# A change to a kernel

A Trainium2 kernel in raw Bass. Each change is traced through the code before it is run; then its result is given, and at the end why.

## The inputs

The reference program's inputs, by name, type and shape:

~~~text
x: float32 [128, 128, 256]
ctx_1024: float32 [128, 128, 256]
L0_xattn_wq_w: float32 [256, 256]
L0_xattn_wq_b: float32 [256]
L0_xattn_wk_w: float32 [256, 256]
L0_xattn_wk_b: float32 [256]
L0_xattn_wv_w: float32 [256, 256]
L0_xattn_wv_b: float32 [256]
L0_xattn_wo_w: float32 [256, 256]
L0_xattn_wo_b: float32 [256]
L0_ffn_gate_w: float32 [256, 16]
L0_ffn_gate_b: float32 [16]
L0_ffn_shared_wg: float32 [256, 128]
L0_ffn_shared_wu: float32 [256, 128]
L0_ffn_shared_wd: float32 [128, 256]
L0_ffn_experts_wg: float32 [16, 256, 128]
L0_ffn_experts_wu: float32 [16, 256, 128]
L0_ffn_experts_wd: float32 [16, 128, 256]
~~~

## The kernel

This version passes the check below. Parts that the changes do not touch are left out, as marked.

~~~python
import concourse.bass as bass
from concourse import mybir
import math
from contextlib import ExitStack
fp32 = mybir.dt.float32
fp16 = mybir.dt.float16
bf16 = mybir.dt.bfloat16
u32 = mybir.dt.uint32
i32 = mybir.dt.int32
ALU = mybir.AluOpType
ACT = mybir.ActivationFunctionType
AX = mybir.AxisListType
P = 128
# ... lines 14 to 17 left out
class Batch:
    def __init__(self, turn, offset, batches, unroll=2):
        self.turn, self.offset, self.batches, self.unroll = turn, offset, batches, unroll
        self.number = turn * unroll + offset
        self.slot = offset % 2
        self.slot4 = offset % 4
        self.slot8 = offset % 8
    def before(self, n):
        return Batch(self.turn, self.offset - n, self.batches, self.unroll)
    def exists(self):
        return not isinstance(self.number, int) or 0 <= self.number < self.batches
def after(engine, signal, batch, each=1, nth=None):
    if batch.exists():
        nth = each if nth is None else nth
        engine.wait_ge(signal, batch.turn * (batch.unroll * each) + batch.offset * each + nth)
def landed(engine, signals, batch, each=16):
# ... lines 34 to 37 left out
def after_up_to(engine, signal, batch, each=1):
# ... lines 39 to 42 left out
def quad_of(batch):
    return Batch(batch.turn, batch.offset // 4, batch.batches // 4, batch.unroll // 4)
# ... lines 45 to 48 left out
def of_pair(pair, j):
    return Batch(pair.turn, 2 * pair.offset + j, 2 * pair.batches, 2 * pair.unroll)
# ... lines 51 to 55 left out
def xattn_moe_kernel(nc, x, ctx_t, wq_t, wq_b, wk_t, wk_b, wv_t, wv_b, wo_t, wo_b,
                     gate_w, gate_b, shared_gu, shared_d, experts_gu, experts_d, out):
    TOKENS, D = x.shape
    BATCHES = TOKENS // P
    E = gate_w.shape[1]
    I = shared_d.shape[0]
    DC = D // P
    HC = 4
    PARTS = 2
    SPLIT = 96
    FIRST = (0, SPLIT)
    COUNT = (SPLIT, BATCHES - SPLIT)
# ... lines 68 to 75 left out
    assert all(n % TURN == 0 for n in PART_TILES) and SPLIT % 4 == 0
# ... lines 77 to 83 left out
    QUAD = 4 * P
    LEAD = 8
    SLOTS = H // 2
    PAIRS = BATCHES // 2
    DRAIN = BATCHES + LEAD
# ... lines 89 to 95 stand in the diff
        for i in range(DRAIN + EARLY // 2):
            step(Batch(0, i, BATCHES, 8))
            if i >= DRAIN:
                for n in range(2 * (i - DRAIN), 2 * (i - DRAIN) + 2):
                    tile_step(Batch(0, n, TILES, TURN))
    def for_experts_and_last(tile_step, last_step):
        taken = 0
        for n in range(EARLY, TILES + LAG + 1):
            tile_step(Batch(0, n, TILES, TURN))
            due = max(0, n + 1 - LAST0) * (SPLIT // 2 - HELD) // (TILES + LAG + 1 - LAST0)
            for q in range(taken, due):
                last_step(Batch(0, q, PAIRS, 4))
            taken = due
        for q in range(taken, PAIRS + 4):
            last_step(Batch(0, q, PAIRS, 4))
# ... lines 111 to 113 left out
    halves_dram = nc.dram_tensor("halves", [2, 4, 3, P, QUAD], fp16).ap()
    with ExitStack() as stack:
        def sb(name, shape, dt=fp32):
            return stack.enter_context(nc.sbuf_tensor(name, shape, dt))
        def pb(name, shape, dt=fp32):
            return stack.enter_context(nc.psum_tensor(name, shape, dt))
        def sem(name):
            return stack.enter_context(nc.semaphore(name))
        wq_sb = sb("wq_sb", [P, DC, D])
        wk_sb = sb("wk_sb", [P, DC, D])
        wv_sb = sb("wv_sb", [P, DC, D])
        wo_sb = sb("wo_sb", [P, DC, D])
        router_sb = sb("router_sb", [P, DC, E])
        gu_sb = sb("gu_sb", [P, DC, 2 * I])
        sd_sb = sb("sd_sb", [P, D])
        eg_sb = sb("eg_sb", [P, E, DC, 2 * I])
        ed_sb = sb("ed_sb", [P, E, D])
        qk_bias = sb("qk_bias", [P, 4])
        wo_b_row = sb("wo_b_row", [1, D])
        gate_b_row = sb("gate_b_row", [1, E])
        bv_col = sb("bv_col", [P, DC])
        bv_rep = sb("bv_rep", [P, DC, P])
# ... lines 136 to 144 left out
        ident = sb("ident", [P, P])
        ident_bf = sb("ident_bf", [P, P], bf16)
        earlier = sb("earlier", [P, P], bf16)
        pick = sb("pick", [P, HC, P], bf16)
        minus_half = sb("minus_half", [P, 1])
        region_start = sb("region_start", [P, PARTS, E])
        slot_all = sb("slot_all", [P, BATCHES, TOP_K])
        expert_all = sb("expert_all", [P, BATCHES, TOP_K])
        kept = sb("kept", [P, BATCHES, 5])
        gate_all = kept[:, :, 0:TOP_K]
# ... lines 155 to 160 stand in the diff
        x_res = [sb(f"x_res{n}", [P, D]) for n in range(8)]
        xn = two("xn", [P, D])
        c_t = two("c_t", [P, DC, QUAD])
        xn_t = two("xn_t", [P, DC, QUAD])
        qk_hi = [sb(f"qk_hi{n}", [P, QUAD], fp16) for n in range(4)]
        qk_lo = [sb(f"qk_lo{n}", [P, QUAD], fp16) for n in range(4)]
        q_room, k_room = two("q_room", [P, SLOTS * QUAD // 2]), two("k_room", [P, SLOTS * QUAD // 2])
        q_t = [room[:].bitcast(fp16).rearrange("p (j t) -> p j t", j=SLOTS) for room in q_room]
        k_t = [room[:].bitcast(fp16).rearrange("p (j t) -> p j t", j=SLOTS) for room in k_room]
# ... lines 170 to 181 left out
        o_t = two("o_t", [P, DC, P])
        x1 = two("x1", [P, D])
        xn2 = [sb(f"xn2_{n}", [P, WIDE]) for n in range(4)]
        xn2_t = two("xn2_t", [P, DC, P])
# ... lines 186 to 210 left out
        gate_sum = sb("gate_sum", [P, BATCHES])
        def carved(room, first, n, shape=(P, D)):
            width = math.prod(shape[1:])
            tiles = [room[:, first + k * width:first + (k + 1) * width] for k in range(n)]
            return tiles if len(shape) == 2 else [a.rearrange("p (c t) -> p c t", c=shape[1]) for a in tiles]
        xe = x_sb
        xe_t = [room[:, :, 2 * P:3 * P] for room in xn_t]
        te, ge = ([room[:, n, 3 * P:3 * P + I] for room in xn_t] for n in range(2))
        he_t = carved(k_room[0], 0, 2, (P, I))
        now_gu = carved(probs[0][:].rearrange("p r c t -> p (r c t)"), 0, 4, (P, DC, 2 * I))
        now_d = carved(v_room, 10 * D, 6)
        ye = carved(probs[1][:].rearrange("p r c t -> p (r c t)"), 0, 8)
        tsh, gsh, hsh_t = (carved(v_room, 4 * n * I, 2, (P, 2 * I)) for n in range(3))
        pair = (P, 2, D)
        y_back = [two_rows for room in q_room for two_rows in carved(room, 0, 2, (P, 2, TOP_K * D))]
        xn3, part = carved(k_room[1], 0, 2, pair), carved(k_room[1], 4 * D, 2, pair)
        total = carved(v_room, 12 * I, 2, pair)
        x1_back = [half for room in c_t for half in carved(room[:].rearrange("p c t -> p (c t)"), 0, 2, pair)]
        xn3_t = [room[:, :, 0:2 * P] for room in xn_t]
# ... lines 230 to 236 stand in the diff
        ps_wo = b6[:, 0:D]
        ps_ot = b6[:, D:2 * D].rearrange("p (c t) -> p c t", c=DC)
        ps_xn = b7[:, 0:D].rearrange("p (c t) -> p c t", c=DC)
        ps_x2 = b7[:, D:2 * D].rearrange("p (c t) -> p c t", c=DC)
        ps_rank = b7[:, 0:E]
        ps_router = b7[:, E:2 * E]
        ps_mt = ps_s[:, 3, :].bitcast(bf16)[:, 0:P]
# ... lines 244 to 252 stand in the diff
        ps_repeated = [b4[:, 0:TC[0] * P], b7[:, 3 * P:3 * P + TC[1] * P]]
        wk_in, wq_in, wv_in, w_in, w_in2 = (sem(n) for n in ("wk_in", "wq_in", "wv_in", "w_in", "w_in2"))
        consts, setup_v, setup_p, setup_pe, setup_done = (
            sem(n) for n in ("consts", "setup_v", "setup_p", "setup_pe", "setup_done"))
# ... lines 257 to 260 left out
        halves_out = [sem(f"halves_out{n}") for n in range(4)]
# ... lines 262 to 264 left out
        names = """stats1_done mv1_done ve1_done rstd1_done xn_done x_res_done
            xn_turned xnt_kept proj_made hi_done lo_done v_made v_done
# ... lines 267 to 274 left out
            centred_done xn3_done both_done xn3_turned xn3_kept gsh_made tsh_done gsh_done hsh_done
            shared_made part_done part2_done
            total_done""".split()
        S = {n: sem(n) for n in names}
# ... lines 279 to 283 left out
        block = stack.enter_context(nc.Block())
# ... lines 285 to 293 left out
            return list(values)
        @block.sync
        def _(sp):
# ... lines 297 to 302 stand in the diff
                             ).then_inc(c_in[q.slot], 16)
# ... lines 304 to 328 stand in the diff
                                 ).then_inc(qk_in[kind][q.slot], 16)
            def fill(n, first, last):
                for e in range(first, last):
                    sp.dma_start(xs_dram[n][e * REGION[n]:e * REGION[n] + P, :], zeros[:]).then_inc(zeroed, 16)
            def load_expert(e):
                if e == 0:
                    sp.dma_start(gu_sb[:], chunked(shared_gu)).then_inc(w_in2, 16)
                    sp.dma_start(sd_sb[:], shared_d).then_inc(w_in2, 16)
                sp.dma_start(eg_sb[:, e], chunked(experts_gu[e])).then_inc(w_in2, 16)
# ... lines 338 to 347 stand in the diff
                if 0 <= i.number - 7 < FILLS:
                    sp.wait_ge(consts, 3)
                    fill(0, E * (i.number - 7) // FILLS, E * (i.number - 6) // FILLS)
                if i.number >= 32 and i.number % 4 == 0 and (i.number - 32) // 4 < E:
                    fill(1, (i.number - 32) // 4, (i.number - 32) // 4 + 1)
                    load_expert((i.number - 32) // 4)
# ... lines 354 to 361 stand in the diff
                    for n in range(len(xe)):
                        load_tile(Batch(0, n, TILES, TURN))
            first_rows = []
# ... lines 365 to 378 left out
            def tile_step(i):
# ... lines 380 to 382 left out
                if i.number == LAST0 - 8:
                    for n in range(2):
                        sp.wait_ge(x1_out[n], BATCHES // 2 * 16)
                    for n in range(2):
                        load_x1(Batch(0, n, PAIRS, 4))
            def load_y(q):
# ... lines 389 to 393 left out
                sp.dma_start(y_back[q.slot4],
                             ys_dram[bass.ds(q.number * (4 * P), 4 * P), :].rearrange("(j p k) d -> p j (k d)", j=2, k=TOP_K)
                             ).then_inc(y_in[q.slot4], 16)
            def load_x1(q):
                after(sp, S["both_done"], q.before(4))
                sp.dma_start(x1_back[q.slot4], pair_rows(x1_dram, q)).then_inc(x1_in[q.slot4], 16)
            def last_step(i):
# ... lines 401 to 405 left out
                if o.exists():
                    after(sp, S["total_done"], o)
                    sp.dma_start(pair_rows(out, o), total[o.slot]).then_inc(total_out[o.slot], 16)
# ... lines 409 to 413 left out
        def _(pool):
# ... lines 415 to 418 left out
            g.memset(minus_half[:], -0.5).then_inc(consts, 1)
# ... lines 420 to 431 left out
            m.then_inc(consts, 1)
            pool.wait_ge(consts, 2)
            def stand(b, k):
                after(pool, stood[k], b.before(1))
                g.tensor_tensor(spare_pool[k][:], minus_half[:], minus_half[:], ALU.add).then_inc(stood[k], 1)
# ... lines 437 to 447 left out
            def scatter(b, k):
                g.indirect_dma_start(
                    xs_dram[part_of(b)][:, :], bass.IndirectOffsetOnAxis(ap=slot_int[b.slot4][:, k:k + 1], axis=0),
                    xn2[b.slot4][:], None).then_inc(sent[k], 16)
# ... lines 452 to 471 left out
            g.memset(ones_e[:], 1.0).then_inc(consts, 1)
            def step(i):
                n, r, w, k, q = i.before(-1), i.before(5), i.before(LEAD + 2), i.before(LEAD + 4), i.before(LEAD + 5)
# ... lines 475 to 479 left out
                if r.exists():
                    if isinstance(i.number, int) and r.number == 0:
# ... lines 482 to 484 left out
                    g.tensor_tensor(x_res[r.slot8][:], x_sb[r.slot8][:, 0:D], attn_bias[:],
                                    ALU.add).then_inc(S["x_res_done"], 1)
                if n.exists():
                    norm_pow(n, ve1, mv1, S["ve1_done"], S["xn_done"], S["rstd1_done"])
# ... lines 489 to 498 left out
            def tile_step(i):
                d = i.before(LAG)
                if d.exists():
                    after(pool, S["dest_done"], four_of(d))
                    after(pool, S["ye_done"], d)
                    g.indirect_dma_start(
                        ys_dram[:, :], bass.IndirectOffsetOnAxis(
                            ap=dest[four_of(d).slot4][:, d.slot4:d.slot4 + 1], axis=0),
# ... lines 507 to 509 left out
            for_attention(step, tile_step)
            for_experts_and_last(tile_step, last_step)
        @block.scalar
        def _(act):
# ... lines 514 to 522 stand in the diff
                    after(act, S["pv_made"], s.before(2))
                    a.activation(probs[s.slot][:, pair:pair + 2, :, :],
                                 ps_s[:, pair:pair + 2, :].rearrange("p r (c t) -> p r c t", c=HC),
                                 ACT.Exp, scale=DH ** -0.5).then_inc(S["probs_done"], 1)
                if w.exists():
                    after(act, S["ot_made"], w)
                    after(act, S["wo_made"], w.before(2))
                    copy(o_t[w.slot][:], ps_ot).then_inc(S["ot_kept"], 1)
                if o.exists():
                    after(act, S["pv_made"], o)
                    after(act, S["o_turned"], o.before(2))
                    copy(o_un[o.slot][:], ps_pv).then_inc(S["pv_kept"], 1)
                if s.exists():
                    after(act, S["max_turned"], s)
                    after(act, S["shifted_made"], s.before(2), 4)
                    copy(max_t[s.slot][:], ps_mt).then_inc(S["max_kept"], 1)
                if p.exists():
# ... lines 540 to 542 left out
                    copy(xn2_t[p.slot][:], ps_x2).then_inc(S["x2_kept"], 1)
                if i.exists():
                    after(act, S["xn_turned"], i)
                    after(act, S["x2_turned"], p)
                    after(act, S["proj_made"], Batch(i.turn, 4 * (i.offset // 4) - 5, BATCHES, i.unroll))
                    copy(xn_t[(i.offset // 4) % 2][:, :, i.slot4 * P:(i.slot4 + 1) * P], ps_xn).then_inc(S["xnt_kept"], 1)
                if s.exists():
                    exps(0)
                if s.exists():
                    exps(2)
                if p.exists():
                    after(act, S["topv_done"], p)
# ... lines 555 to 569 stand in the diff
                    after(act, S["pv_made"], b.before(8))
                    copy(v_sb[b.slot8][:, :, 0:DH], ps_v.rearrange("p (h w) -> p h w", h=H)
                         ).then_inc(S["v_done"], 1)
                if w.exists():
# ... lines 574 to 577 left out
            def tile_step(i):
                t, d = i.before(1), i.before(LAG)
                if d.exists():
                    after(act, S["ye_made"], d)
                    landed(act, ye_out, d.before(8))
                    copy(ye[d.slot8], pe_y).then_inc(S["ye_done"], 1)
                if i.exists():
                    after(act, S["xe_turned"], i)
                    after(act, S["ge_made"], i.before(2))
                    copy(xe_t[i.slot][:], pe_xe[i.slot]).then_inc(S["xe_kept"], 1)
                if t.exists():
                    after(act, S["ge_made"], t)
                    after(act, S["ge_done"], t.before(2))
                    a.activation(te[t.slot][:], pe_gu[t.slot][:, 0:P], ACT.Tanh, scale=0.5
                                 ).then_inc(S["te_done"], 1)
            def last_step(i):
# ... lines 594 to 596 left out
                if i.exists():
                    landed(act, x1_in, i)
                    after(act, S["xn3_turned"], i.before(2))
                    for j in range(2):
                        b = of_pair(i, j)
                        m = a.activation(xn3[i.slot][:, j, :], x1_back[i.slot4][:, j, :], ACT.Identity,
                                         bias=of_batch(b, 2), scale=of_batch(b, 3))
                    m.then_inc(S["xn3_done"], 1)
                    after(act, S["part_done"], i.before(4))
                    for j in range(2):
                        b = of_pair(i, j)
                        m = a.activation(both[b.slot8][:], x1_back[i.slot4][:, j, :], ACT.Identity,
                                         bias=of_batch(b, 2), scale=of_batch(b, 4))
                    m.then_inc(S["both_done"], 1)
# ... lines 611 to 622 stand in the diff
        def _(dve):
            v = nc.vector
            def stand(slot):
                v.memset(spare_dve[slot][:], 0.0)
            dve.wait_ge(consts, 1)
# ... lines 628 to 631 left out
            v.tensor_scalar(ident[:], col_iota[:], row_iota[:, 0:1], None, ALU.is_equal)
# ... lines 633 to 635 left out
            def turn_biases():
                dve.wait_ge(consts, 2)
                dve.wait_ge(w_in, 16 * 5)
                v.tensor_copy(bv_rep[:], bv_col[:, :].unsqueeze(2).to_broadcast([P, DC, P])).then_inc(setup_p, 1)
            def keep_biases():
                dve.wait_ge(setup_pe, 1)
                v.tensor_copy(attn_bias[:], b6[:, 0:D])
                v.tensor_copy(gate_bias[:], b6[:, D:D + E]).then_inc(setup_done, 1)
# ... lines 644 to 652 left out
            def normalise(b, source, target, mv, ready, done):
                after(dve, ready, b)
                v.tensor_scalar(target[b.offset % len(target)][:, 0:D], source[b.offset % len(source)][:, 0:D], mv[b.slot][:, 0:1],
                                mv[b.slot][:, 2:3], ALU.subtract, ALU.mult).then_inc(done, 1)
            def normalise_x(b):
                after(dve, S["xn_turned"], b.before(2))
                normalise(b, x_sb, xn, mv1, S["rstd1_done"], S["xn_done"])
            first_batch = Batch(0, 0, BATCHES)
            landed(dve, x_in, first_batch)
            v.bn_stats(stats1[0][:], x_sb[0][:, 0:D]).then_inc(S["stats1_done"], 1)
            moments(first_batch, stats1, mv1, "stats1_done", "mv1_done", "xn_done")
            with_eps(first_batch, mv1, ve1, "mv1_done", "ve1_done", "rstd1_done")
            dve.wait_ge(setup_v, 2)
            for c in range(HC):
                v.tensor_scalar(pick[:, c, :], row_mod4[:, 0:1].to_broadcast([P, P]), float(c),
# ... lines 668 to 674 stand in the diff
                    after(dve, S["max_lo_done"], s.before(2))
                    v.tensor_reduce(neg_max[s.slot][:, pair:pair + 2, :],
                                    ps_s[:, pair:pair + 2, :].rearrange("p r (c t) -> p r c t", c=HC),
                                    axis=AX.X, op=ALU.max, negate=True).then_inc(S["max_taken"], 1)
# ... lines 679 to 689 left out
                if w.exists():
                    after(dve, S["wo_made"], w)
                    after(dve, S["x_res_done"], w)
# ... lines 693 to 701 left out
                if n.exists():
                    moments(n, stats1, mv1, "stats1_done", "mv1_done", "xn_done")
# ... lines 704 to 753 left out
                if k.exists():
# ... lines 755 to 758 left out
                    v.tensor_copy(slot_int[k.slot4][:], slot_all[:, bass.ds(k.number, 1), :].rearrange("p a b -> p (a b)")
# ... lines 760 to 768 left out
                if p.exists():
# ... lines 770 to 775 left out
                                    expert_all[:, bass.ds(p.number, 1), :].rearrange("p a b -> p (a b)").unsqueeze(2).to_broadcast([P, TOP_K, E]),
                                    ALU.is_equal).then_inc(S["chosen_done"], 1)
                    after(dve, S["chosen_done"], p)
# ... lines 779 to 789 stand in the diff
                if 0 <= 3 * (i.number - BATCHES - 4) <= DIGITS + 3:
                    for n in range(3):
                        turn_step(0, 3 * (i.number - BATCHES - 4) + n)
            def table_step(g, n):
                along = lambda t: t.unsqueeze(2).to_broadcast([P, TC[g], E])
                across = lambda t: t.unsqueeze(1).to_broadcast([P, TC[g], E])
                if n == 0:
                    dve.wait_ge(S["counted"], g + 1)
                    dve.wait_ge(consts, 3)
# ... lines 799 to 802 left out
                elif n == 1:
                    m = v.tensor_scalar_add(count_int[g][:], rows_of[g][:], float(P - 1))
                elif n == 2:
                    m = v.tensor_scalar(tiles_int[g][:], count_int[g][:], P.bit_length() - 1, None, ALU.logical_shift_right)
                elif n == 3:
                    m = v.tensor_copy(tiles[g][:], tiles_int[g][:])
                elif n == 4:
                    m = v.tensor_tensor_scan(tiles_end[g][:], ones_e[:], tiles[g][:], 0.0, ALU.mult, ALU.add)
                elif n == 5:
# ... lines 812 to 814 left out
                elif n == 6:
                    m = v.scalar_tensor_tensor(back[g][:], tiles[g][:], float(P), rows_of[g][:], ALU.mult, ALU.subtract)
                elif n == 7:
# ... lines 818 to 820 left out
                elif n == 8:
                    m = v.tensor_scalar(tile_iota[g][:], tile_iota[g][:], last_tile[g][:, 0:1], None, ALU.min)
                elif n == 9:
                    m = v.tensor_tensor(per_tile[g][:, 0], across(tiles_end[g][:]), along(tile_iota[g][:]), ALU.is_le)
                elif n == 10:
                    v.tensor_tensor(per_tile[g][:, 1], per_tile[g][:, 0], across(tiles[g][:]), ALU.mult)
                    m = v.tensor_tensor(per_tile[g][:, 2], across(final[g][:]), along(tile_iota[g][:]), ALU.is_equal)
                elif n == 11:
# ... lines 829 to 874 left out
            def finish_kept(n):
                if n == 0:
                    dve.wait_ge(S["norm_kept"], BATCHES)
                    v.scalar_tensor_tensor(kept[:, :, 2], kept[:, :, 2], -1.0, kept[:, :, 3], ALU.mult, ALU.mult)
                    v.tensor_scalar_add(kept[:, :, 4], kept[:, :, 3], 1.0).then_inc(S["norm_ready"], 1)
                if n == 1:
                    dve.wait_ge(S["gate_exp"], BATCHES)
# ... lines 882 to 933 left out
            def tile_step(i):
# ... lines 935 to 937 left out
                if i.slot4 == 0 and i.exists():
# ... lines 939 to 941 left out
                if i.slot4 == 0 and i.exists():
                    place_rows(i)
                if t.exists():
                    after(dve, S["te_done"], t)
                    v.scalar_tensor_tensor(ge[t.slot][:], te[t.slot][:], 1.0, pe_gu[t.slot][:, 0:I],
                                           ALU.add, ALU.mult).then_inc(S["ge_done"], 1)
                if i.slot4 == 0 and i.exists():
                    set_rows(i)
                if t.exists():
                    after(dve, S["ge_done"], t)
                    after(dve, S["ye_made"], t.before(2))
                    v.scalar_tensor_tensor(he_t[t.slot][:], ge[t.slot][:], 0.5, pe_gu[t.slot][:, I:2 * I],
# ... lines 954 to 960 left out
            def last_step(i):
                t, d = i.before(1), i.before(2)
                if d.exists():
                    after(dve, S["both_done"], d)
                    after(dve, S["total_done"], d.before(2))
                    landed(dve, y_in, d)
                    for j in range(2):
                        b = of_pair(d, j)
                        m = v.scalar_tensor_tensor(part[d.slot][:, j, :], y_back[d.slot4][:, j, 0:D], of_batch(b, 0), both[b.slot8][:],
                                                   ALU.mult, ALU.add)
                    m.then_inc(S["part_done"], 1)
# ... lines 972 to 978 stand in the diff
                    for j in range(2):
                        b = of_pair(d, j)
                        m = v.scalar_tensor_tensor(part[d.slot][:, j, :], y_back[d.slot4][:, j, D:2 * D], of_batch(b, 1),
                                                   part[d.slot][:, j, :], ALU.mult, ALU.add)
                    m.then_inc(S["part2_done"], 1)
# ... lines 984 to 996 stand in the diff
            for_experts_and_last(tile_step, last_step)
        @block.tensor
        def _(pe):
            t = nc.tensor
            t_ = nc.tensor.transpose
            def mm(dst, left, right, first=True, last=True, shared=False):
                return t.matmul(dst, left, right, start=first, stop=last, skip_group_check=shared)
            pe.wait_ge(setup_v, 2)
            def make_biases():
                pe.wait_ge(w_in, 16 * 5)
                pe.wait_ge(setup_p, 1)
                for c in range(DC):
                    mm(b6[:, 0:D], bv_rep[:, c, :], wo_sb[:, c, :], c == 0, False)
# ... lines 1010 to 1016 stand in the diff
                    q = quad_of(s).slot
                    return q_t[q][g, 2 * c + r // 2, tokens], k_t[q][g, 2 * c + r // 2, tokens]
                def scores(pair):
                    after(pe, S["probs_done"], s.before(1), 2, pair // 2 + 1)
                    for c in range(HC):
                        for r in (pair, pair + 1):
                            q, k = halves(r, c)
# ... lines 1024 to 1029 stand in the diff
                    scores(0)
                    scores(2)
                if w.exists():
                    after(pe, S["o_done"], w)
                    after(pe, S["x1_done"], w.before(1))
                    for c in range(DC):
                        m = t.transpose(ps_ot[:, c, :], o_sb[w.slot][:, c * P:(c + 1) * P], ident[:])
                    m.then_inc(S["ot_made"], 1)
                if o.exists():
                    after(pe, S["probs_done"], o, 2)
                    after_up_to(pe, S["v_done"], i.before(4))
                    for c in range(HC):
                        for r in range(4):
                            g = slice(32 * r, 32 * r + 32)
                            m = mm(ps_pv[g, c, :], v_sb[o.slot8][:, 4 * c + r, :], probs[o.slot][:, r, c, :])
                    m.then_inc(S["pv_made"], 1)
                if w.exists():
                    after(pe, S["ot_kept"], w)
                    for c in range(DC):
                        m = mm(ps_wo, o_t[w.slot][:, c, :], wo_sb[:, c, :], c == 0, c == DC - 1)
# ... lines 1050 to 1054 left out
                if i.exists():
                    after(pe, S["xn_done"], i)
                    for c in range(DC):
                        m = t.transpose(ps_xn[:, c, :], xn[i.slot][:, c * P:(c + 1) * P], ident[:])
                    m.then_inc(S["xn_turned"], 1)
                if p.exists():
                    after(pe, S["xn2_done"], p)
                    for c in range(DC):
                        m = t.transpose(ps_x2[:, c, :], xn2[p.slot4][:, c * P:(c + 1) * P], ident[:])
# ... lines 1064 to 1068 left out
                if o.exists():
                    after(pe, S["pv_kept"], o)
                    for c in range(HC):
                        m = t.transpose(b5[:, c * P:(c + 1) * P], o_un[o.slot][:, c, :], ident[:])
                    m.then_inc(S["o_turned"], 1)
                if s.exists():
                    after(pe, S["max_kept"], s)
                    for c in range(HC):
                        for r in range(4):
                            q, key_rows = halves(r, c)
                            mm(ps_s[:, r, c * P:(c + 1) * P], key_rows, q, c == 0, False, True)
                    for c in range(HC):
                        for r in range(4):
                            g = slice(32 * r, 32 * r + 32)
                            m = mm(ps_s[:, r, c * P:(c + 1) * P], pick[g, c, :], max_t[s.slot][g, :],
# ... lines 1084 to 1086 left out
                if k.exists():
# ... lines 1088 to 1091 left out
                    mm(ps_rank, earlier[:], chosen_bf[k.slot][:], True, False)
                    mm(ps_rank, ones_bf[:], seen[part_of(k)][:], False, True).then_inc(S["rank_made"], 1)
                    if k.number == SPLIT + 1:
                        mm(ps_count, ones_bf[:], seen[0][:]).then_inc(S["counted"], 1)
                if p.exists():
                    after(pe, S["x2_kept"], p)
                    after(pe, S["xnt_kept"], i)
# ... lines 1099 to 1118 stand in the diff
                    make_biases()
                    pe.wait_ge(wv_in, 16)
                if b.exists():
                    after_first(pe, (S["o_done"], o), (S["v_done"], b.before(1)))
                    for c in range(DC):
                        m = mm(ps_v, c_t[quad_of(b).slot][:, c, b.slot4 * P:(b.slot4 + 1) * P], wv_sb[:, c, :],
                               c == 0, c == DC - 1)
                    m.then_inc(S["v_made"], 1)
                if i.number == BATCHES + 3:
                    pe.wait_ge(S["lo_done"], BATCHES)
                    turn_tables(0)
                if i.number == BATCHES + 5:
                    spread_repeated(0)
            def turn_tables(g):
                pe.wait_ge(S["table"], g * TABLE_STEPS + COLUMN_STEPS)
                for c in range(TC[g]):
                    m = mm(ps_rows[g][:, c * P:(c + 1) * P], table_col[g][:, 1, c:c + 1], ident[:])
                m.then_inc(S["tables_turned"], 1)
                spread_table(g, 0, ps_experts[g])
            def spread_table(g, n, table):
                for c in range(TC[g]):
                    m = mm(table[:, c * P:(c + 1) * P], table_col[g][:, n, c:c + 1].to_broadcast([P, P]), ident[:])
# ... lines 1141 to 1145 left out
            def tile_step(i):
                t, d = i.before(1), i.before(LAG)
                if i.number == 0:
                    pe.wait_ge(w_in2, (2 * E + 2) * 16)
                    pe.wait_ge(S["probs_done"], 2 * BATCHES)
                if i.number == EARLY:
                    pe.wait_ge(S["seen_done"], BATCHES)
                    pe.wait_ge(S["rank_done"], BATCHES)
                    pe.wait_ge(S["biased_done"], BATCHES)
                    mm(ps_count, ones_bf[:], seen[1][:]).then_inc(S["counted"], 1)
# ... lines 1156 to 1159 left out
                if d.exists():
                    after(pe, S["he_done"], d)
                    after(pe, S["ye_done"], d.before(1))
                    mm(pe_y, he_t[d.slot][:], now_d[d.number % 6]).then_inc(S["ye_made"], 1)
                if i.exists():
                    landed(pe, xe_in, i)
                    after(pe, S["xe_kept"], i.before(2))
                    for c in range(DC):
                        m = t_(pe_xe[i.slot][:, c, :], xe[i.slot8][:, c * P:(c + 1) * P], ident[:])
                    m.then_inc(S["xe_turned"], 1)
                if t.exists():
# ... lines 1171 to 1173 left out
                    for n in range(2):
                        for c in range(DC):
                            m = mm(pe_gu[t.slot][:, n * P:(n + 1) * P], now_gu[t.slot4][:, c, n * I:(n + 1) * I],
                                   xe_t[t.slot][:, c, :], c == 0, c == DC - 1)
                    m.then_inc(S["ge_made"], 1)
            def last_step(i):
                t, d = i.before(1), i.before(2)
                if i.number == 0:
                    for name in ("lo_done", "o_done", "v_done", "ot_kept", "x1_done"):
                        pe.wait_ge(S[name], BATCHES)
# ... lines 1184 to 1207 stand in the diff
def kernel(**inputs):
    import numpy as np
    import concourse.bacc as bacc
# ... lines 1211 to 1215 left out
    D = x.shape[-1]
# ... lines 1217 to 1219 left out
    arrays = {
# ... lines 1221 to 1223 left out
        "wv_t": turned("L0_xattn_wv_w"), "wv_b": np.ascontiguousarray(a["L0_xattn_wv_b"].reshape(-1, P).T),
# ... lines 1225 to 1233 left out
    operands = [nc.dram_tensor(name, value.shape, fp32, kind="ExternalInput").ap() for name, value in arrays.items()]
    out = nc.dram_tensor("out", (x.shape[0] * x.shape[1], D), fp32, kind="ExternalOutput").ap()
# ... lines 1236 to 1238 left out
~~~

## The check

Each version is built for the chip and then run in the instruction-level simulator with its race detector on. The run must end, and the outputs must be finite and agree with the reference within bounds. A version can fail by a data race, a semaphore race, a deadlock, NaN or inf, wrong values, a read of memory that it has not written, or a refusal by the build. The simulator fills memory that was never written with NaN and refuses most reads of bytes that still belong to an earlier tile.

## Change 1, to the kernel above

~~~diff
--- before.py
+++ after.py
@@ -89,7 +89,12 @@
     EARLY = 10
     LAST0 = PART_TILES[0] + LAG + 3
     HELD = 2
+    TAIL0 = SPLIT // 2 - HELD + 2
     WIDE = D + 2
+    def projections_at(i):
+        if i.number < 6:
+            return [Batch(0, n, BATCHES, 8) for n in {2: (0,), 3: (1, 2, 3)}.get(i.number, ())]
+        return [i.before(2)] if i.before(2).exists() else []
     def part_of(batch):
         return int(batch.number >= SPLIT)
     def for_attention(step, tile_step):
@@ -155,6 +160,7 @@
         seen = [sb(f"seen{n}", [P, E], bf16) for n in range(PARTS)]
         def two(name, shape, dt=fp32):
             return [sb(f"{name}{n}", shape, dt) for n in range(2)]
+        spare_act = sb("spare_act", [P, 1])
         spare_pool, spare_dve = two("spare_pool", [P, 1]), two("spare_dve", [P, 1])
         x_all = sb("x_all", [P, 8, WIDE])
         x_sb = [x_all[:, n, :] for n in range(8)]
@@ -230,7 +236,8 @@
         both = x_res
         ps_s = pb("ps_s", [P, 4, 512])
         b4, b5, b6, b7 = (pb(f"b{n}", [P, 512]) for n in (4, 5, 6, 7))
-        ps_proj = b4[:, :]
+        def ps_proj(job):
+            return ps_s[:, job.slot4, :] if job.number < 4 else b4[:, :]
         ps_pv = b5[:, :].rearrange("p (c t) -> p c t", c=HC)
         ps_o = b5[:, :].rearrange("p (c r w) -> p c r w", c=HC, r=4)
         ps_v = b5[:, 0:D]
@@ -244,9 +251,16 @@
         pe_xe = [ps_s[:, n, 0:D].rearrange("p (c t) -> p c t", c=DC) for n in range(2)]
         pe_gu = [ps_s[:, 2 + n, 0:2 * P] for n in range(2)]
         pe_y = b4[:, 0:D]
-        pe_sh = b5[:, :]
-        pe_gsh = b6[:, :]
-        pe_xn3 = b7[:, :].rearrange("p (c t) -> p c t", c=DC)
+        def paired(q, bank, second):
+            return second if q.number >= TAIL0 and q.number % 2 else bank[:, :]
+        def pe_sh(q):
+            return paired(q, b5, ps_s[:, 0, :])
+        def pe_gsh(q):
+            return paired(q, b6, ps_s[:, 1, :])
+        def pe_xn3(q):
+            return paired(q, b7, ps_s[:, 2, :]).rearrange("p (c t) -> p c t", c=DC)
+        def room_of(q):
+            return q.before(1) if q.number < TAIL0 else q.before(2)
         ps_count = b7[:, 2 * E:3 * E]
         ps_rows = [b4[0:1, 0:TC[0] * P], b7[0:1, 0:TC[1] * P]]
         ps_experts = [b4[:, 2 * P:2 * P + TC[0] * P], b7[:, 2 * P:2 * P + TC[1] * P]]
@@ -297,6 +311,10 @@
             chunked = lambda w: w.rearrange("(c p) n -> p c n", p=P)
             def load_x(n):
                 sp.dma_start(x_sb[n.slot8][:, 0:D], rows(x, n)).then_inc(x_in[n.slot8], 16)
+            def load_x_when_free(n):
+                after(sp, S["x_res_done"], n.before(8))
+                after(sp, S["xn_done"], n.before(8))
+                load_x(n)
             def load_ctx(q):
                 tokens = bass.ds(q.number * QUAD, QUAD)
                 sp.dma_start(c_t[q.slot][:], ctx_t[:, tokens].rearrange("(c p) t -> p c t", p=P)
@@ -304,25 +322,27 @@
             load_x(Batch(0, 0, BATCHES))
             sp.dma_start(wk_sb[:], chunked(wk_t)).then_inc(wk_in, 16)
             load_ctx(Batch(0, 0, BATCHES // 4))
-            for b in (1, 2):
+            for b in (1, 2, 3):
                 load_x(Batch(0, b, BATCHES))
             sp.dma_start(qk_bias[:, 0:2], wk_b).then_inc(wk_in, 16)
-            sp.dma_start(wv_sb[:], chunked(wv_t)).then_inc(wv_in, 16)
             sp.dma_start(wq_sb[:], chunked(wq_t)).then_inc(wq_in, 16)
             sp.dma_start(qk_bias[:, 2:4], wq_b).then_inc(wq_in, 16)
+            sp.dma_start(wv_sb[:], chunked(wv_t)).then_inc(wv_in, 16)
             for dst, src in ((bv_col[:], wv_b), (wo_sb[:], chunked(wo_t)), (wo_b_row[:], wo_b), (gate_b_row[:], gate_b),
                              (router_sb[:], chunked(gate_w))):
                 sp.dma_start(dst, src).then_inc(w_in, 16)
-            def keep_halves(job):
+            def write_halves(job):
                 kind, q = job.slot4, quad_of(job)
-                room, stacked, group = halves_dram[q.slot, kind], (k_t, q_t)[kind // 2][q.slot], 64 * (kind % 2)
+                room = halves_dram[q.slot, kind]
                 after(sp, S["lo_done"], job)
-                writes = ((0, qk_hi), (1, qk_lo), (2, qk_hi))[:3 if kind < 2 else 2]
-                for block, half in writes:
+                for block, half in ((0, qk_hi), (1, qk_lo), (2, qk_hi))[:3 if kind < 2 else 2]:
                     if kind == 0 and block == 2:
                         after(sp, S["shifted_made"], job.before(5), 4)
                     sp.dma_start(room[block], half[kind][:]).then_inc(halves_out[kind], 16)
-                after(sp, halves_out[kind], q, 16 * len(writes))
+            def read_halves(job):
+                kind, q = job.slot4, quad_of(job)
+                room, stacked, group = halves_dram[q.slot, kind], (k_t, q_t)[kind // 2][q.slot], 64 * (kind % 2)
+                after(sp, halves_out[kind], q, 48 if kind < 2 else 32)
                 for n, block in enumerate((0, 1) if kind < 2 else (0, 0)):
                     sp.dma_start(stacked[group + 32 * n:group + 32 * n + 32],
                                  room[block:block + 2].rearrange("a (d j) t -> (a d) j t", j=SLOTS)
@@ -338,10 +358,8 @@
                 sp.dma_start(ed_sb[:, e], experts_d[e]).then_inc(w_in2, 16)
             def step(i):
                 job, w, n = i.before(3), i.before(LEAD + 2), i.before(-3)
-                if n.exists():
-                    after(sp, S["x_res_done"], n.before(8))
-                    after(sp, S["xn_done"], n.before(8))
-                    load_x(n)
+                if n.exists() and n.number not in (3, 8):
+                    load_x_when_free(n)
                 if i.slot4 == 3 and i.before(-1).exists():
                     after(sp, S["v_made"], i.before(4))
                     load_ctx(quad_of(i.before(-1)))
@@ -354,8 +372,17 @@
                 if w.exists():
                     after(sp, S["x1_done"], w)
                     sp.dma_start(rows(x1_dram, w), x1[w.slot][:]).then_inc(x1_out[w.slot], 16)
-                if job.exists():
-                    keep_halves(job)
+                if i.number == 4:
+                    first_jobs = [Batch(0, k, BATCHES, 8) for k in range(4)]
+                    for k in (1, 2, 3):
+                        write_halves(first_jobs[k])
+                    for k in (1, 2):
+                        read_halves(first_jobs[k])
+                    load_x_when_free(Batch(0, 8, BATCHES, 8))
+                    read_halves(first_jobs[3])
+                elif job.exists() and job.number in (0, *range(4, BATCHES)):
+                    write_halves(job)
+                    read_halves(job)
                 if i.number == DRAIN - 1:
                     sp.wait_ge(S["x_res_done"], BATCHES)
                     sp.wait_ge(S["xn_done"], BATCHES)
@@ -514,9 +541,11 @@
             a = nc.scalar
             def copy(dst, src):
                 return a.activation(dst, src, ACT.Copy)
+            act.wait_ge(consts, 1)
+            copy(spare_act[:], minus_half[:])
             act.wait_ge(setup_v, 1)
             def step(i):
-                job, b, s, o = i.before(2), i.before(3), i.before(LEAD), i.before(LEAD + 1)
+                b, s, o = i.before(3), i.before(LEAD), i.before(LEAD + 1)
                 w, p = i.before(LEAD + 2), i.before(LEAD + 3)
                 def exps(pair):
                     after(act, S["shifted_made"], s, 4, pair + 2)
@@ -555,15 +584,15 @@
                     a.activation(kept[:, bass.ds(p.number, 1), 0:2],
                                  top_v[p.slot][:, 0:TOP_K].rearrange("p (a b) -> p a b", a=1),
                                  ACT.Exp, scale=-1.0).then_inc(S["gate_exp"], 1)
-                if job.exists():
+                for job in projections_at(i):
                     kind = job.slot4
-                    if isinstance(job.number, int) and job.number == 0:
+                    if job.number == 0:
                         act.wait_ge(wk_in, 32)
-                    if isinstance(job.number, int) and job.number == 2:
+                    if job.number == 2:
                         act.wait_ge(wq_in, 32)
                     after(act, S["proj_made"], job)
                     after(act, halves_out[kind], quad_of(job).before(1), 48 if kind < 2 else 32)
-                    a.activation(qk_hi[kind][:], ps_proj, ACT.Identity, bias=qk_bias[:, kind:kind + 1]
+                    a.activation(qk_hi[kind][:], ps_proj(job), ACT.Identity, bias=qk_bias[:, kind:kind + 1]
                                  ).then_inc(S["hi_done"], 1)
                 if b.exists():
                     after(act, S["v_made"], b)
@@ -611,12 +640,12 @@
                 if t.exists():
                     after(act, S["gsh_made"], t)
                     after(act, S["gsh_done"], t.before(2))
-                    a.activation(tsh[t.slot][:], pe_gsh[:, 0:2 * P], ACT.Tanh, scale=0.5
+                    a.activation(tsh[t.slot][:], pe_gsh(t)[:, 0:2 * P], ACT.Tanh, scale=0.5
                                  ).then_inc(S["tsh_done"], 1)
                 if i.exists():
                     after(act, S["xn3_turned"], i)
                     after(act, S["gsh_made"], i.before(2))
-                    copy(xn3_t[i.slot], pe_xn3).then_inc(S["xn3_kept"], 1)
+                    copy(xn3_t[i.slot], pe_xn3(i)).then_inc(S["xn3_kept"], 1)
             for_attention(step, tile_step)
             for_experts_and_last(tile_step, last_step)
         @block.vector
@@ -668,7 +697,7 @@
                                 None, ALU.is_equal)
             normalise_x(first_batch)
             def step(i):
-                n, job, s, o = i.before(-1), i.before(2), i.before(LEAD), i.before(LEAD + 1)
+                n, s, o = i.before(-1), i.before(LEAD), i.before(LEAD + 1)
                 w, p, k = i.before(LEAD + 2), i.before(LEAD + 3), i.before(LEAD + 4)
                 def maxima(pair):
                     after(dve, S["scores_made"], s, 2, pair // 2 + 1)
@@ -779,11 +808,11 @@
                     after(dve, S["seen_done"], p.before(2))
                     v.tensor_tensor(chosen_bf[p.slot][:], chosen[p.slot][:, 0, :], chosen[p.slot][:, 1, :],
                                     ALU.add).then_inc(S["chosen_bf_done"], 1)
-                if job.exists():
+                for job in projections_at(i):
                     kind = job.slot4
                     after(dve, S["hi_done"], job)
                     after(dve, halves_out[kind], quad_of(job).before(1), 48 if kind < 2 else 32)
-                    v.scalar_tensor_tensor(qk_lo[kind][:], ps_proj, qk_bias[:, kind:kind + 1], qk_hi[kind][:],
+                    v.scalar_tensor_tensor(qk_lo[kind][:], ps_proj(job), qk_bias[:, kind:kind + 1], qk_hi[kind][:],
                                            ALU.add, ALU.subtract).then_inc(S["lo_done"], 1)
                 if k.exists() and 0 <= 2 * (k.number - SPLIT - 1) < TABLE_STEPS:
                     table_step(0, 2 * (k.number - SPLIT - 1) + 1)
@@ -972,7 +1001,7 @@
                 if t.exists():
                     after(dve, S["tsh_done"], t)
                     after(dve, S["hsh_done"], t.before(2))
-                    v.scalar_tensor_tensor(gsh[t.slot][:], tsh[t.slot][:], 1.0, pe_gsh[:, 0:2 * P],
+                    v.scalar_tensor_tensor(gsh[t.slot][:], tsh[t.slot][:], 1.0, pe_gsh(t)[:, 0:2 * P],
                                            ALU.add, ALU.mult).then_inc(S["gsh_done"], 1)
                 if d.exists():
                     after(dve, S["part_done"], d)
@@ -984,13 +1013,13 @@
                 if t.exists():
                     after(dve, S["gsh_done"], t)
                     after(dve, S["shared_made"], t.before(2))
-                    v.scalar_tensor_tensor(hsh_t[t.slot][:], gsh[t.slot][:], 0.5, pe_gsh[:, 2 * P:4 * P],
+                    v.scalar_tensor_tensor(hsh_t[t.slot][:], gsh[t.slot][:], 0.5, pe_gsh(t)[:, 2 * P:4 * P],
                                            ALU.mult, ALU.mult).then_inc(S["hsh_done"], 1)
                 if d.exists():
                     after(dve, S["part2_done"], d)
                     after(dve, S["shared_made"], d)
                     landed(dve, total_out, d.before(2))
-                    v.tensor_tensor(total[d.slot].rearrange("p j d -> p (j d)"), pe_sh,
+                    v.tensor_tensor(total[d.slot].rearrange("p j d -> p (j d)"), pe_sh(d),
                                     part[d.slot].rearrange("p j d -> p (j d)"), ALU.add
                                     ).then_inc(S["total_done"], 1)
             for_attention(step, tile_step)
@@ -1010,7 +1039,7 @@
                 mm(b6[:, 0:D], ones_row[:], wo_b_row[:], False, True)
                 mm(b6[:, D:D + E], ones_row[:], gate_b_row[:]).then_inc(setup_pe, 1)
             def step(i):
-                job, b, s, o = i.before(2), i.before(3), i.before(LEAD), i.before(LEAD + 1)
+                b, s, o = i.before(3), i.before(LEAD), i.before(LEAD + 1)
                 w, p, k = i.before(LEAD + 2), i.before(LEAD + 3), i.before(LEAD + 4)
                 def halves(r, c):
                     g, tokens = slice(64 * (r % 2), 64 * (r % 2) + 64), slice(s.slot4 * P, (s.slot4 + 1) * P)
@@ -1024,6 +1053,8 @@
                             m = mm(ps_s[:, r, c * P:(c + 1) * P], q, k)
                     m.then_inc(S["scores_made"], 1)
                 if s.exists():
+                    if s.number == 0:
+                        pe.wait_ge(S["lo_done"], 4)
                     if s.slot4 == 0:
                         for kind in range(4):
                             landed(pe, qk_in[kind], quad_of(s), 32)
@@ -1099,20 +1130,21 @@
                     for c in range(DC):
                         m = mm(ps_router, xn2_t[p.slot][:, c, :], router_sb[:, c, :], c == 0, c == DC - 1)
                     m.then_inc(S["logits_made"], 1)
-                if job.exists():
+                for job in projections_at(i):
                     kind, q = job.slot4, quad_of(job)
                     weights, source = ((wk_sb, c_t), (wq_sb, xn_t))[kind // 2]
-                    if isinstance(job.number, int) and job.number == 0:
+                    if job.number == 0:
                         pe.wait_ge(wk_in, 32)
-                    if isinstance(job.number, int) and job.number == 2:
+                    if job.number == 2:
                         pe.wait_ge(wq_in, 32)
                     if kind == 0:
                         landed(pe, c_in, q)
                     if kind == 2:
                         after(pe, S["xnt_kept"], job.before(-1))
-                    after(pe, S["lo_done"], job.before(1))
+                    if job.number > 4:
+                        after(pe, S["lo_done"], job.before(1))
                     for c in range(DC):
-                        m = mm(ps_proj, weights[:, c, (kind % 2) * P:(kind % 2 + 1) * P], source[q.slot][:, c, :],
+                        m = mm(ps_proj(job), weights[:, c, (kind % 2) * P:(kind % 2 + 1) * P], source[q.slot][:, c, :],
                                c == 0, c == DC - 1)
                     m.then_inc(S["proj_made"], 1)
                 if isinstance(i.number, int) and i.number == 3:
@@ -1184,24 +1216,24 @@
                     pe.wait_ge(S["tables_kept"], 2 * PARTS)
                 if t.exists():
                     after(pe, S["xn3_kept"], t)
-                    after(pe, S["hsh_done"], t.before(1))
+                    after(pe, S["hsh_done"], room_of(t))
                     for n in range(2):
                         for c in range(DC):
-                            m = mm(pe_gsh[:, n * 2 * P:(n + 1) * 2 * P], gu_sb[:, c, n * I:(n + 1) * I],
+                            m = mm(pe_gsh(t)[:, n * 2 * P:(n + 1) * 2 * P], gu_sb[:, c, n * I:(n + 1) * I],
                                    xn3_t[t.slot][:, c, :], c == 0, c == DC - 1)
                     m.then_inc(S["gsh_made"], 1)
                 if i.exists():
                     after(pe, S["xn3_done"], i)
-                    after(pe, S["xn3_kept"], i.before(1))
+                    after(pe, S["xn3_kept"], room_of(i))
                     for c in range(DC):
                         for j in range(2):
-                            m = t_(pe_xn3[:, c, j * P:(j + 1) * P], xn3[i.slot][:, j, c * P:(c + 1) * P], ident[:])
+                            m = t_(pe_xn3(i)[:, c, j * P:(j + 1) * P], xn3[i.slot][:, j, c * P:(c + 1) * P], ident[:])
                     m.then_inc(S["xn3_turned"], 1)
                 if d.exists():
                     after(pe, S["hsh_done"], d)
-                    after(pe, S["total_done"], d.before(1))
+                    after(pe, S["total_done"], room_of(d))
                     for j in range(2):
-                        m = mm(pe_sh[:, j * D:(j + 1) * D], hsh_t[d.slot][:, j * P:(j + 1) * P], sd_sb[:])
+                        m = mm(pe_sh(d)[:, j * D:(j + 1) * D], hsh_t[d.slot][:, j * P:(j + 1) * P], sd_sb[:])
                     m.then_inc(S["shared_made"], 1)
             for_attention(step, tile_step)
             for_experts_and_last(tile_step, last_step)
~~~

### Trace

1. The hunks, in order.
- Constants: `TAIL0 = SPLIT // 2 - HELD + 2` = 96//2 - 2 + 2 = 48. `projections_at` moves jobs 1 to 3 into step 3.
- `spare_act` is a new [P, 1] fp32 tile.
- `ps_proj(job)` uses `ps_s` banks 0..3 for jobs 0..3 and b4 afterwards.
- `paired` sends `pe_sh`, `pe_gsh` and `pe_xn3` of odd q >= 48 to `ps_s` banks 0, 1, 2; `room_of` picks the tile whose release is awaited.
- SP: x 3 is loaded early, wv after wq, halves are split into write and read, and step 4 is a special case that includes load 8.
- ACT: a first copy into `spare_act`, the projections loop, and `pe_gsh(t)`, `pe_xn3(i)`.
- DVE: the projections loop, `pe_gsh(t)`, `pe_sh(d)`.
- PE: `lo_done >= 4` before scores 0, a `lo_done` wait only for `job.number > 4`, and `room_of` in `last_step`.

2. Are all jobs made exactly once? Step 2 gives job 0, step 3 gives 1, 2, 3, and steps 4 and 5 give none. Step 6 gives `i.before(2)` = 4, and step BATCHES+1 gives the last. PE, ACT and DVE use the same list, so the order of `proj_made`, `hi_done` and `lo_done` agrees.

3. `spare_act`: ACT waits `consts` 1. The printed increments are `minus_half`, `m` and `ones_e`, and the largest printed wait is 3, so the first increment appears to be that of `minus_half`. The destination is SBUF, it is read by nobody, and it costs 4 bytes per partition. The full space total cannot be formed.

4. Can PE step 3 stall? Job 2 waits `xnt_kept` for batch 3, value 4. ACT step 3 makes that copy ahead of its projections loop, after `xn_turned` 4, which PE step 3 issues before its projections. x 3 comes from `for b in (1, 2, 3)`. Jobs 1 to 3 no longer wait for DVE, so `make_biases` after them is reached. No cycle is seen.

5. Banks of the early jobs: job 0 is in bank 0, and jobs 1, 2, 3 are in banks 1, 2, 3. DVE reads bank k after `hi_done` of that job, while PE or ACT may be on a different bank. The skill page on PSUM forbids two engines in one bank and quadrant together, and that is respected. Scores 0 overwrite `ps_s` at step 8, after `pe.wait_ge(S["lo_done"], 4)`; `lo_done` 4 follows `hi_done` 4. Job 4 is the first projection in b4, and job 5 waits `lo_done` 5. These banks hold.

6. SP step 4: x 4, 5, 6 were loaded at steps 1, 2, 3, and x 7 is loaded at step 4. Writes 1, 2, 3 wait `lo_done` 2, 3, 4, all obtainable from compute step 3. Reads wait `halves_out[kind]` 48, 48, 32, which match three, three and two writes. Load 8 waits `x_res_done` 1, from Pool step 5. Reaching that needs x up to 5, which is already loaded. Lines 482-484, the bias wait, are left out. Step 5 skips x 8, and steps 5 and 6 skip jobs 2 and 3. Step 7 takes job 4.

7. Is `xn_t` or `c_t` reused too early? Batch 8's copy waits `proj_made` of 4*2-5 = 3, value 4. Context quad 2 waits `v_made` of batch 3, which follows jobs 0 and 1 on PE. Neither buffer is reused early.

8. When does the tail begin? At the last tile, `due` = 46, so `last_step` 46 and later run after all tile steps. The first odd tail tile is 49. PE has by then waited `he_done` of every tile, so the readers of `pe_gu` in `ps_s` have finished. `xe_t` feeds those matmuls; its wait lies in left-out lines 1171-1173. The upper banks look free.

9. Which bank precedes tile 48? `paired(47, ...)`: 47 < 48 gives the first bank. `paired(48, ...)`: even, so the first bank again. Yet `room_of(48)` is `q.before(2)` = 46, because 48 is not below `TAIL0`. The preceding user is 47. Does another wait cover it?

10. xn3, b7: PE step 48 handles t = 47 first with `after(pe, S["xn3_kept"], t)`, so tile 47's copy is complete before transpose 48 writes b7. That one is covered.

11. gsh, b6: PE step 48 writes tile 47 into b6. At step 49, t = 48 waits `xn3_kept` 49 and `hsh_done` for 46, value 47. DVE still has to read b6 for tile 47 in `gsh` and `hsh_t`. `xn3_kept` of 48 comes from ACT, whose step 48 issues the tanh of tile 47 and then the copy; it does not wait for `gsh_done` of 47, only of 45. PE step 48's d = 46 waits `hsh_done` for 46 only. Nothing orders matmul 48 into b6 behind DVE's reads of tile 47. The old wait, `after(pe, S["hsh_done"], t.before(1))`, named 47.

12. sh, b5: PE step 49 writes tile 47, and DVE step 49 reads it in `total`. DVE's order within step 49 is hsh 48, then total 47. PE step 50, d = 48, waits `hsh_done` for 48 and `total_done` for `room_of(48)` = 46. Both are met before total 47 has run, since hsh 48 directly precedes it on DVE. PE then writes b5 while DVE reads b5. `landed(dve, total_out, ...)` can only delay DVE further. PE step 50's other waits are `xn3_kept` 49 and 48, `hsh_done` 47 and `xn3_done` 50. None of these requires `total_done` 47: ACT's `xn3` 50 waits `xn3_turned` 48, and its `both` waits `part_done` 46.

13. Does tile 48 exist? SPLIT is 96 and the second part holds BATCHES - 96 batches, a positive multiple for the code to have two parts, so PAIRS exceeds 48. Tile 49 waits for 47 and uses the other banks, and tile 50 waits for 48, its true predecessor. Only the crossover is one tile short.

14. Weighing: the start-up rearrangement appears closed. The tail crossover leaves two PE writes, b6 first and then b5, unordered with DVE reads of tile 47. The skill page on PSUM says the chip does not arbitrate a shared bank but raises a collision. No missing signal causes a hang, and wrong values would be a consequence of the same overlap. The forecast is a data race at tile 48.

Verdict before the run: it fails with a data race (chance of passing: 4 in 100).

### Result

The version failed with a data race.

~~~text
PsumBankConflict: PSUM bank conflict (core 0): PE WRITE(b6) and the earlier DVE READ(b6) both use PSUM bank 6, partitions 0-31, and nothing orders them: the earlier instruction is DVE instruction #6010 and engine PE is only synchronized with DVE instructions through #6004.
Prior Instruction I-40176 : DVE TensorScalarPtr wait:S[shared_made]>=46 out=[dt.float32@v_room_set+1280:[[4096, 128], [1, 256]]] in=[dt.float32@v_room_set+768:[[4096, 128], [1, 256]], 0.5, dt.float32@b6_set+256:[[512, 128], [1, 256]]] op0=AluOpType.mult reverse0=False op1=AluOpType.mult reverse1=False apply_transpose=False is_tensor_scalar_addr=False is_scalar_tensor_tensor=True is_tensor_tensor_scan=False negate_second_output=False  update:S[hsh_done]++1
Current Instruction I-59308 :  PE Matmult wait:S[hsh_done]>=47 out=[dt.float32@b6_set:[[512, 128], [1, 256]]] in=[dt.float32@xn_t0_set:[[1024, 128], [1, 256]], dt.float32@gu_sb_set:[[512, 128], [1, 128]]] start_tensor_calc=True stop_tensor_calc=False tile_size=(128, 128) tile_position=(0, 0) 
~~~

## Trying a fix

Step 11 already found this fault. The PE write waits `hsh_done` >= 47, which is tile 46, and so is tile 48's matmul. DVE #6010 waits `shared_made` >= 46, tile 45, and so is tile 47's `hsh_t` read at `b6` + 256. `room_of` must treat tile 48 like the earlier ones.

~~~diff
--- before.py
+++ after.py
@@ -261,5 +261,5 @@
             return paired(q, b7, ps_s[:, 2, :]).rearrange("p (c t) -> p c t", c=DC)
         def room_of(q):
-            return q.before(1) if q.number < TAIL0 else q.before(2)
+            return q.before(1) if q.number <= TAIL0 else q.before(2)
         ps_count = b7[:, 2 * E:3 * E]
         ps_rows = [b4[0:1, 0:TC[0] * P], b7[0:1, 0:TC[1] * P]]
~~~

Tile 48 now waits for tile 47 at all three banks, which also closes the `b5` overlap of step 12. Tile 49 opens the second banks, and from 50 on the previous user is two tiles back. The waits at 48 are those of the old code and form no cycle: `hsh_done` 48 and `total_done` 48 need only earlier PE work. The risk left is a hidden fault at the `ps_s` hand-over or in start-up lines left out. Chance of passing: 88 in 100.

The patched version passed the check.

The pass confirms that the `<=` orders tile 48's PE writes behind tile 47's DVE reads; the patched version was not run on a chip. The patch cures the fault. It gives up only tile 48's look-back to 46, which was unsafe at `b6` and `b5`; the second banks for odd tiles from 49 stay. The same line serves `b5`, `b6` and `b7`, and the printed lines show no other place to mend.

## Why change 1 failed

The skill page on PSUM gives the rule: two engines in one bank and quadrant must be ordered. Before the change, `after(pe, S["hsh_done"], t.before(1))` and `after(pe, S["total_done"], d.before(1))` gave that order, since each bank's previous user was always the tile just before.

That page says the chip does not arbitrate, raises `PSUM_COLLISION` and can return wrong reads. On a chip the two accesses could collide, and where a matmul of tile 48 came first, DVE would read its values in place of tile 47's (not run).

The trace in hindsight. Step 11, prepared by step 9, decided it.

Step 1 is false in that `projections_at` moves job 1: the old `i.before(2)` already made job 1 at step 3, and only jobs 2 and 3 move there.

Step 6 is false in "Reads wait `halves_out[kind]` 48, 48, 32, which match three, three and two writes". For jobs 1, 2 and 3, `48 if kind < 2 else 32` gives 48, 32, 32, matching three, two and two writes. The waits still match.

Step 12's `b5` overlap comes from the same line; the check stopped at `b6`, so no run showed it alone. The patched version lacks it, because `room_of` of tile 48 is tile 47 there.

Step 3 guessed which memset comes first, and step 13 inferred that tile 48 exists; the message settles the latter. Steps 6 and 8 left lines 482-484 and 1171-1173 open.

To carry over. When a change moves alternate tiles to a second PSUM bank from some tile on, list the bank and the awaited predecessor for the tiles on both sides of the switch. If the switch falls on a tile that stays in the old bank, that tile still follows its immediate predecessor there.
